# A change to a kernel

A Trainium2 kernel in raw Bass. Each change is traced through the code before it is run; then its result is given, and at the end why.

## The inputs

From the reference program:

~~~python
kernel_name = 'mk_flamingo_gated_d1_seqx_r4_69a3da'
~~~

The reference program's inputs, by name, type and shape:

~~~text
x: float32 [8, 256, 1024]
ctx_4096: float32 [8, 256, 1024]
g_xattn: float32 [1]
g_ffn: float32 [1]
L0_xattn_Wt: float32 [256, 256]
L0_xattn_Wp: float32 [256, 256]
L0_xattn_Wg: float32 [256, 256]
L0_xattn_Wz: float32 [256, 32]
L0_xattn_gn_w: float32 [256]
L0_xattn_gn_b: float32 [256]
L0_ffn_A_w: float32 [512, 1024]
L0_ffn_B_w: float32 [1024, 512]
L0_ffn_Wq_w: float32 [16, 1024]
L0_ffn_keys: float32 [64, 16]
~~~

## The kernel

This version passes the check below. Parts that the changes do not touch are left out, as marked.

~~~python
# ... lines 1 to 6 stand in the diff
    ALU = mybir.AluOpType
    ACT = mybir.ActivationFunctionType
    NB, C, D = x.shape
    P = 128
    T = C // P
    HALF = 512
    NH = D // HALF
    GROUP = Wz.shape[1]
    GPT = P // GROUP
    NN = A_w.shape[0]
    NE, RD = keys.shape
    RANK = NN // NE
    KD = D // P
    KN = NN // P
    ZC = NN + NE
    ZH = ZC // 2
    E0 = ZH // RANK
    E1 = NE - E0
    EPS = 1e-5
    FFN_SCALE = 32 / 16
    TAKEN = -3.0e38
    USES = T * NH
# ... lines 29 to 41 left out
    with ExitStack() as stack:
        def sb(name, shape, dt=f32):
            return stack.enter_context(nc.sbuf_tensor(name, shape, dt))
        def sem(name):
            return stack.enter_context(nc.semaphore(name))
        def sems(name, n):
            return [sem(f"{name}{i}") for i in range(n)]
# ... lines 49 to 52 left out
        Wu_hi, Wu_lo = sb("Wu_hi", [P, T, C], f32r), sb("Wu_lo", [P, T, C], f32r)
        x_sb, c_sb = sb("x_sb", [P, T, D]), sb("c_sb", [P, T, D])
        c_hi, c_lo = sb("c_hi", [P, T, D], f32r), sb("c_lo", [P, T, D], f32r)
        q_hi, q_lo = sb("q_hi", [P, T, D], f32r), sb("q_lo", [P, T, D], f32r)
        ln_sb = sb("ln_sb", [P, T, D])
        uw_sb = sb("uw_sb", [P, T, D])
        xt_sb = sb("xt_sb", [P, T, D])
        res_sb = sb("res_sb", [P, T, D])
        o_sb = sb("o_sb", [P, T, D])
        g_sb = sb("g_sb", [P, 2, HALF])
        hT_hi, hT_lo = sb("hT_hi", [P, T, KD * P], f32r), sb("hT_lo", [P, T, KD * P], f32r)
        zg_sb = sb("zg_sb", [P, T, NN])
# ... lines 65 to 88 stand in the diff
        wt_nat = o_sb[:, 1, 0:half].rearrange("p (t c) -> p t c", t=T)
        wz_nat = o_sb[:, 1, half:half + T * P].rearrange("p (t m) -> p t m", t=T)
        wz_in_rows = o_sb[:, 1, half + T * P:half + T * P + T * GROUP].rearrange("p (t i) -> p t i", t=T)
        wq_nat = zg_sb[0:RD, :, :].rearrange("r t n -> r (t n)")
        keys_nat = g_sb[0:NE, 0, 0:RD]
        wzT = g_sb[:, 1, 0:T * P].rearrange("p (t o) -> p t o", t=T)
        keysT = g_sb[0:RD, 1, T * P:T * P + NE]
        lots = [stage[:, :], res_sb[:, 0, :], res_sb[:, 1, :]]
        N_LOTS = KN + KD // 2
        z_ps = [stack.enter_context(nc.psum_tensor(f"z_ps{i}", [P, HALF], f32)) for i in range(2)]
        t_ps = [stack.enter_context(nc.psum_tensor(f"t_ps{i}", [P, HALF], f32)) for i in range(2)]
        w_ps = [stack.enter_context(nc.psum_tensor(f"w_ps{i}", [P, HALF], f32)) for i in range(4)]
        x_in, c_in, c_in_first, gates_in = sem("x_in"), sem("c_in"), sem("c_in_first"), sem("gates_in")
        wz_in, wt_in = sem("wz_in"), sem("wt_in")
        wp_in, wg_in, keys_in, wq_in, gn_in = sem("wp_in"), sem("wg_in"), sem("keys_in"), sem("wq_in"), sem("gn_in")
        lot_in = sems("lot_in", N_LOTS)
        o_free = sems("o_free", T)
        pool_set, consts, wz_blocks, tanh_done, c_scaled, c_lo_first = (
            sem("pool_set"), sem("consts"), sem("wz_blocks"), sem("tanh_done"), sem("c_scaled"),
            sem("c_lo_first"))
        prep_done, prep_hi, prep_lo = sem("prep_done"), sem("prep_hi"), sem("prep_lo")
        x_var, x_rstd, xt_done, q_done, q_hi_s, q_lo_s = (
            sem("x_var"), sem("x_rstd"), sem("xt_done"), sems("q_done", T), sems("q_hi_s", T), sem("q_lo_s"))
        c_hi_s, c_lo_s = sems("c_hi_s", T), sem("c_lo_s")
        u_done, u_copied = sems("u_done", USES), sems("u_copied", USES)
        g_done, g_copied = sems("g_done", USES), sems("g_copied", USES)
# ... lines 115 to 121 stand in the diff
            sems("z_done", T), sems("max_done", T), sems("exp_done", T), sems("zg_done", T))
        zT_done, zT_hi_s, zT_lo_s = sems("zT_done", T), sems("zT_hi_s", T), sems("zT_lo_s", T)
        out_done, out_added = sems("out_done", USES), sems("out_added", USES)
        dve_step = sem("dve_step")
        stack.enter_context(nc.allow_non_contiguous_dma(reason="norm weights and gates: a few hundred bytes"))
        block = stack.enter_context(nc.Block())
        SMALL = ["wz", "keys", "wu", "router", "wg", "wp"]
# ... lines 129 to 139 left out
        def groups_after_pg(k, i):
            n = after_u[-1] + 2 * k + i
            return [n] if n < n_late else []
# ... lines 143 to 147 left out
        def prep_dest(n):
            kind, i, g = PREP[n]
            ps = prep_bank(n)
# ... lines 151 to 161 left out
            if kind == "router":
                cols = slice(NN, NN + NE)
# ... lines 164 to 171 left out
        def _(sp):
            sp.dma_start(wz_in_rows, Wz.rearrange("(t p) i -> p t i", p=P)).then_inc(wz_in, 16)
            sp.dma_start(wt_nat, Wt.rearrange("(t p) c -> p t c", p=P)).then_inc(wt_in, 16)
            sp.dma_start(c_sb[:, 0, :], sample(c_v, 0)[:, 0, :]).then_inc(c_in_first, 16)
            sp.dma_start(c_sb[:, 1:T, :], sample(c_v, 0)[:, 1:T, :]).then_inc(c_in, 16)
            sp.dma_start(wg_nat, Wg.rearrange("(t p) c -> p t c", p=P)).then_inc(wg_in, 16)
            sp.dma_start(wp_nat, Wp.rearrange("(t p) c -> p t c", p=P)).then_inc(wp_in, 16)
            sp.dma_start(x_sb[:, :, :], sample(x_v, 0)).then_inc(x_in, 16)
            def load_lot(j):
                place = lots[j % len(lots)]
                if j >= len(lots):
                    sp.wait_ge(prep_done, LOT_DONE[j - len(lots)])
                if j < KN:
                    sp.dma_start(place, a_v[j]).then_inc(lot_in[j], 16)
                else:
                    sp.dma_start(place.rearrange("p (t n) -> p t n", t=2), b_v[j - KN]).then_inc(lot_in[j], 16)
            for j in range(len(lots)):
                load_lot(j)
            sp.dma_start(gates[:, 0:1], g_xattn.partition_broadcast(P)).then_inc(gates_in, 16)
            sp.dma_start(gates[:, 1:2], g_ffn.partition_broadcast(P)).then_inc(gates_in, 16)
            sp.dma_start(gnw[:, :], gn_w.rearrange("(t p) -> p t", p=P)).then_inc(gn_in, 16)
            sp.dma_start(gnb[:, :], gn_b.rearrange("(t p) -> p t", p=P)).then_inc(gn_in, 16)
# ... lines 194 to 200 stand in the diff
            def store(b, n):
                for t in range(T):
                    sp.wait_ge(out_added[NH * t + NH - 1], n + 1)
                    sp.dma_start(tile_of(o_v, b, t), o_sb[:, t, :]).then_inc(o_free[t], 16)
            load(1, 1)
            with sp.Fori(0, NB - 2) as b:
                load(b + 2, sp.snap(b + 2))
                store(b, b + 1)
            store(NB - 2, NB - 1)
            for k in range(USES):
                t, h = divmod(k, NH)
                cols = slice(h * HALF, (h + 1) * HALF)
                sp.wait_ge(out_added[k], NB + 1)
                sp.dma_start(o_v[NB - 1, t][:, cols], o_sb[:, t, cols]).then_inc(o_free[t], 16)
            for t in range(T):
                sp.wait_ge(o_free[t], 16 * (NB + NH))
        @block.gpsimd
# ... lines 218 to 224 stand in the diff
                pool.wait_ge(c_hi_s[t], n)
                if t == 0:
                    pool.wait_ge(p_done[USES - 1], prev)
                return pool.tensor_tensor(c_lo[:, t, :], c_sb[:, t, :], c_hi[:, t, :].bitcast(f32), ALU.subtract)
            def x_root(n):
                pool.wait_ge(x_var, n)
                pool.tensor_tensor(x_rs[:, :], x_ve[:, :], minus_half[:, :], ALU.pow).then_inc(x_rstd, 1)
            def query_low(n):
                for t in range(T):
                    pool.wait_ge(q_hi_s[t], n)
                    last = pool.tensor_tensor(q_lo[:, t, :], ln_sb[:, t, :], q_hi[:, t, :].bitcast(f32),
                                              ALU.subtract)
                last.then_inc(q_lo_s, 1)
# ... lines 238 to 247 stand in the diff
            for k in range(USES):
                t, h = divmod(k, NH)
                at = (slice(None), t, slice(h * HALF, (h + 1) * HALF))
# ... lines 251 to 269 stand in the diff
            act.dma_start(wq_nat, Wq).then_inc(wq_in, 16)
            def prep(n):
                src, hi, lo = prep_dest(n)
                act.wait_ge(prep_done, n + 1)
                act.activation(hi, src, ACT.Copy).then_inc(prep_hi, 1)
            def ctx_hi(n, prev):
                if prev is None:
                    act.wait_ge(c_in_first, 16)
                else:
                    act.wait_ge(c_in, act_c_in)
                    act.wait_ge(p_done[USES - 1], prev)
                for t in range(T):
                    if prev is None and t > 0:
                        act.wait_ge(c_in, 16)
                    act.activation(c_hi[:, t, :], c_sb[:, t, :], ACT.Copy).then_inc(c_hi_s[t], 1)
            def query_hi(n):
                for t in range(T):
# ... lines 287 to 301 stand in the diff
                    act.wait_ge(p_reduced[k - 2], n)
                act.activation(g_sb[:, k % 2, :], w_ps[2 * (k % 2)][:, :], ACT.Copy).then_inc(g_copied[k], 1)
            def hT_high(t, n):
                for g in range(2):
                    k = 2 * t + g
                    act.wait_ge(hT_done[k], n)
                    act.activation(hT_hi[:, t, g * HALF:(g + 1) * HALF], t_ps[g][:, :], ACT.Copy)\
                       .then_inc(hT_hi_s[k], 1)
            def zT_high(t, n):
                act.wait_ge(zT_done[t], n)
                act.activation(zT_hi[:, t, :], t_ps[0][:, :], ACT.Copy).then_inc(zT_hi_s[t], 1)
            def exps(t, n):
                act.wait_ge(max_done[t], n)
                act.activation(ex[:, :], sc[:, :], ACT.Exp, bias=neg_max[:, 0:1]).then_inc(exp_done[t], 1)
            def scale_ctx(k):
                t, h = divmod(k, NH)
                at = (slice(None), t, slice(h * HALF, (h + 1) * HALF))
                if k == 0:
                    act.wait_ge(tanh_done, 1)
                act.activation(xt_sb[at], c_sb[at], ACT.Copy, scale=tg[:, 0:1]).then_inc(c_scaled, 1)
            for n in range(n_first - 1):
                prep(n)
# ... lines 324 to 332 stand in the diff
            act.activation(tg[:, :], gates[:, :], ACT.Tanh).then_inc(tanh_done, 1)
            for k in range(USES):
                g_copy(k, 1)
                for i in range(2):
                    for n in groups_after_pg(k, i):
# ... lines 338 to 366 stand in the diff
            exps(1, NB)
            zT_high(1, NB)
        @block.vector
        def _(dve):
            steps = [0]
            def step(instruction):
                instruction.then_inc(dve_step, 1)
                steps[0] += 1
            def settle():
                dve.wait_ge(dve_step, steps[0])
            def fresh_steps():
                settle()
                dve.sem_clear(dve_step)
                steps[0] = 0
            def prep(n):
                src, hi, lo = prep_dest(n)
                dve.wait_ge(prep_hi, n + 1)
                if lo is None:
                    dve.engine_nop().then_inc(prep_lo, 1)
                    return
                last = dve.tensor_tensor(lo, src, hi.bitcast(f32), ALU.subtract)
                if n < n_late:
                    last.then_inc(prep_lo, 1)
                else:
                    last.then_inc(out_added[n - n_late], 1)
            def x_stats(n, n_dma):
                dve.wait_ge(x_in, n_dma)
                for t in range(T):
                    for h in range(NH):
                        step(dve.bn_stats(x_st[:, t, 6 * h:6 * h + 6], x_sb[:, t, h * HALF:(h + 1) * HALF]))
                settle()
                for t in range(T):
                    step(dve.bn_aggr(x_mv[:, t, :], x_st[:, t, :]))
                settle()
                dve.tensor_scalar(x_ve[:, :], x_mv[:, :, 1], EPS, None, ALU.add).then_inc(x_var, 1)
            def x_plus_ctx(n, n_dma):
# ... lines 403 to 420 stand in the diff
                dve.tensor_scalar(neg_max[:, :], top_a[:, 0:1], -1.0, None, ALU.mult).then_inc(max_done[t], 1)
                step(dve.match_replace(sc1[:, :], top_a[:, :], sc[:, :], TAKEN))
                settle()
                step(dve.max(top_b[:, :], sc1[:, :]))
                settle()
                step(dve.match_replace(sc2[:, :], top_b[:, :], sc1[:, :], TAKEN))
                settle()
                dve.wait_ge(exp_done[t], n)
                step(dve.scalar_tensor_tensor(eg[:, :], sc2[:, :], TAKEN, ex[:, :], ALU.is_equal, ALU.mult,
                                              accum_out=g_sum[:, :]))
# ... lines 431 to 440 stand in the diff
                k = 2 * t + g
                at = (slice(None), t, slice(g * HALF, (g + 1) * HALF))
                dve.wait_ge(hT_hi_s[k], n)
                dve.tensor_tensor(hT_lo[at], t_ps[g][:, :], hT_hi[at].bitcast(f32), ALU.subtract)\
                   .then_inc(hT_lo_s[k], 1)
            def hT_low(t, n):
                for g in range(2):
                    hT_low_part(t, g, n)
            def zT_low(t, n):
# ... lines 450 to 466 stand in the diff
                dve.wait_ge(mean_read, n)
                step(dve.tensor_tensor(u_dev[:, :], u_mv[:, :, 0], g_mean[:, :], ALU.subtract))
                settle()
# ... lines 470 to 475 stand in the diff
                dve.wait_ge(g_copied[k], n)
                if h > 0:
                    dve.wait_ge(p_reduced[k - 1], n)
                dve.wait_ge(p_done[k], n)
                dve.tensor_tensor_reduce(out=g_sb[:, k % 2, :], in0=w_ps[2 * (k % 2) + 1][:, :],
                                         in1=g_sb[:, k % 2, :], scale=1.0,
                                         scalar=0.0 if h == 0 else att_half[:, t:t + 1],
                                         op0=ALU.mult, op1=ALU.add, accum_out=into).then_inc(p_reduced[k], 1)
            def slopes(n):
                dve.wait_ge(va_sum, n)
                dve.tensor_copy(va[:, :], t_ps[1][:, 0:2 * T]).then_inc(va_read, 1)
                dve.wait_ge(va_read, n)
                step(dve.scalar_tensor_tensor(a2[:, :], va[:, 0:T], float(GROUP * GROUP), va[:, 0:T],
                                              ALU.mult, ALU.mult))
                step(dve.scalar_tensor_tensor(att[:, :], va[:, 0:T], float(GROUP), gnw_t[:, :],
                                              ALU.mult, ALU.mult))
                settle()
                for t in range(T):
                    last = dve.tensor_scalar(y_ve[:, t:t + 1], a2[:, t:t + 1], va[:, T + t:T + t + 1], EPS,
                                             ALU.mult, ALU.add)
                last.then_inc(y_var, 1)
# ... lines 497 to 535 stand in the diff
                cols = slice(h * HALF, (h + 1) * HALF)
                if h == 0:
                    dve.wait_ge(o_free[t], n_dma)
                if k == 0:
                    dve.wait_ge(res_done, n)
                dve.wait_ge(out_done[k], n)
                dve.scalar_tensor_tensor(o_sb[:, t, cols], w_ps[k][:, :], tg2[:, 0:1], res_sb[:, t, cols],
                                         ALU.mult, ALU.add).then_inc(out_added[k], 1)
# ... lines 544 to 550 left out
            for g in range(GPT):
                rows = slice(g * GROUP, g * GROUP + GROUP)
                last = dve.tensor_copy(wz_nat[rows, :, rows], wz_in_rows[rows, :, :])
            last.then_inc(wz_blocks, 1)
            for n in range(n_first - 1):
                prep(n)
            for t in range(T):
                dve.wait_ge(c_hi_s[t], 1)
                dve.tensor_tensor(c_lo[:, t, :], c_sb[:, t, :], c_hi[:, t, :].bitcast(f32), ALU.subtract)\
                   .then_inc(c_lo_first if t == 0 else c_lo_s, 1)
            prep(n_first - 1)
            x_stats(1, 16)
            for k in range(USES):
                for n in groups_after_u(k):
# ... lines 565 to 576 stand in the diff
            step(dve.tensor_scalar(gnb_t[:, :], gnb[:, :], tg[:, 0:1], None, ALU.mult))
            step(dve.tensor_scalar(tg2[:, :], tg[:, 1:2], FFN_SCALE, None, ALU.mult))
            for k in range(USES):
                if k > 0:
                    for n in groups_after_pg(k, 0):
                        prep(n)
                reduce_pg(k, 1)
                if k == MEANS_AT[0]:
                    group_deviation(1)
# ... lines 586 to 592 stand in the diff
            finish_attention(1, late_groups)
# ... lines 594 to 604 stand in the diff
                for k in range(USES):
                    reduce_pg(k, m)
                    if k == 1:
                        zT_low(1, n)
                finish_attention(m, lambda k: add_out(k, n, n_dma))
# ... lines 610 to 616 stand in the diff
            for k in range(USES):
                add_out(k, NB, 16 * NB)
                if k == 0:
                    zT_low(1, NB)
        @block.tensor
        def _(pe):
            def prep(n):
                kind, i, g = PREP[n]
                ps = prep_bank(n)
                if n >= n_late:
                    k = n - n_late
                    pe.wait_ge(g_copied[USES - 2 + k // 2] if k % 2 == 0 else p_reduced[USES - 2 + k // 2], 1)
                elif n >= 2:
                    pe.wait_ge(prep_lo, n - 1)
                if kind in ("wp", "wg"):
                    nat, arrived = (wp_nat, wp_in) if kind == "wp" else (wg_nat, wg_in)
                    pe.wait_ge(arrived, 16)
                    for o in range(T):
                        for c in range(T):
                            last = pe.transpose(ps[:, c * C + o * P:c * C + o * P + P],
                                                nat[:, o, c * P:c * P + P], ident[:, :])
                elif kind == "wz":
                    pe.wait_ge(wz_blocks, 1)
                    for o in range(T):
                        last = pe.transpose(ps[:, o * P:o * P + P], wz_nat[:, o, :], ident[:, :])
                elif kind == "wu":
                    pe.wait_ge(wt_in, 16)
                    pe.wait_ge(prep_hi, SMALL.index("wz") + 1)
                    for o in range(T):
                        for c in range(T):
                            last = pe.matmul(ps[:, c * C + o * P:c * C + o * P + P],
                                             wt_nat[:, o, c * P:c * P + P], wzT[:, o, :], start=True, stop=True)
                elif kind == "keys":
                    pe.wait_ge(keys_in, 16)
                    last = pe.transpose(ps[0:RD, 0:NE], keys_nat, ident[0:NE, 0:NE])
                elif kind == "router":
                    pe.wait_ge(wq_in, 16)
                    pe.wait_ge(prep_hi, SMALL.index("keys") + 1)
                    for k in range(KD):
                        last = pe.matmul(ps[:, k * NE:k * NE + NE], wq_nat[:, k * P:k * P + P], keysT,
                                         start=True, stop=True)
                elif kind == "a":
                    pe.wait_ge(lot_in[i], 16)
                    for k in range(4):
                        d = (4 * g + k) * P
                        last = pe.transpose(ps[:, k * P:k * P + P], lots[i % len(lots)][:, d:d + P], ident[:, :])
                else:
                    j = KN + i // 2
                    pe.wait_ge(lot_in[j], 16)
                    for k in range(KN):
# ... lines 667 to 686 stand in the diff
                    first = 2 * (k % 2)
                    pe.wait_ge(u_copied[first] if k < 2 else g_copied[k - 2], n)
                    product(w_ps[first][:, :], Wg_hi, Wg_lo, c_hi, c_lo, k, g_done[k])
                    between(k, 0)
                    if k == 0:
                        pe.wait_ge(q_lo_s, n)
                    pe.wait_ge(u_copied[first + 1] if k < 2 else p_reduced[k - 2], n)
                    product(w_ps[first + 1][:, :], Wp_hi, Wp_lo, q_hi, q_lo, k, p_done[k])
                    between(k, 1)
            def group_means(n):
                pe.wait_ge(u_stats, n)
                pe.matmul(t_ps[1][:, 0:T], group_mean[:, :], u_mv[:, :, 0], start=True, stop=True)\
                  .then_inc(mean_sum, 1)
            def group_att_var(n):
                pe.wait_ge(mean_read, n)
                pe.wait_ge(p_reduced[USES - 1], n)
                pe.matmul(t_ps[1][:, 0:2 * T], group_mean[:, :], att_var[:, :], start=True, stop=True)\
# ... lines 704 to 716 stand in the diff
                        pe.wait_ge(hT_lo_s[2 * t + k // 4], n)
                    row = slice(k * P, k * P + P)
                    for h, w in ((hT_hi, A_hi), (hT_hi, A_lo), (hT_lo, A_hi)):
                        for i in range(2):
                            last = pe.matmul(banks[i][:, 0:ZH], h[:, t, row], w[:, k, i * ZH:(i + 1) * ZH],
                                             start=(k == 0 and h is hT_hi and w is A_hi),
                                             stop=(k == KD - 1 and h is hT_lo))
                    if k == 3 and middle:
                        middle()
                last.then_inc(z_done[t], 1)
            def zT(t, n):
                pe.wait_ge(zg_done[t], n)
                for k in range(KN):
                    last = pe.transpose(t_ps[0][:, k * P:k * P + P], zg_sb[:, t, k * P:k * P + P], ident[:, :])
                last.then_inc(zT_done[t], 1)
            def out_product(k, n, middle=None):
                t, h = divmod(k, NH)
                cols = slice(h * HALF, (h + 1) * HALF)
                pe.wait_ge(zT_lo_s[t], n)
                for j in range(KN):
                    row = slice(j * P, j * P + P)
                    for z, w in ((zT_hi, B_hi), (zT_hi, B_lo), (zT_lo, B_hi)):
                        last = pe.matmul(w_ps[k][:, :], z[:, t, row], w[:, j, cols],
                                         start=(j == 0 and z is zT_hi and w is B_hi),
                                         stop=(j == KN - 1 and z is zT_lo))
                    if j == KN // 2 - 1 and middle:
                        middle()
                last.then_inc(out_done[k], 1)
# ... lines 745 to 753 left out
            def prep_after_pg(k, i):
                if (k, i) == MEANS_AT:
                    pe.wait_ge(prep_lo, groups_after_pg(2, 0)[-1] + 1)
# ... lines 757 to 759 left out
                for n in groups_after_pg(k, i):
                    prep(n)
            pg_products(1, prep_after_pg)
            pe.wait_ge(prep_lo, n_late)
# ... lines 764 to 775 stand in the diff
                pe.wait_ge(zg_done[0], n)
                z_product(1, n)
                pe.wait_ge(hT_lo_s[3], n)
                group_means(m)
                def between(k, i):
                    if (k, i) == (2, 0):
                        pe.wait_ge(zT_lo_s[0], n)
                        zT(1, n)
                pg_products(m, between)
                pe.wait_ge(g_copied[2], m)
                out_product(0, n, lambda: group_att_var(m))
# ... lines 787 to 808 stand in the diff
                pe.wait_ge(hT_lo_s[2], NB)
                zT(0, NB)
            z_product(1, NB, first_gated, banks=w_ps[NH:USES])
            for k in range(NH):
                pe.wait_ge(out_added[k], NB)
                out_product(k, NB, (lambda: zT(1, NB)) if k == 1 else None)
            for k in range(NH, USES):
# ... lines 816 to 833 left out
~~~

## The check

Each version is built for the chip and then run in the instruction-level simulator with its race detector on. The run must end, and the outputs must be finite and agree with the reference within bounds. A version can fail by a data race, a semaphore race, a deadlock, NaN or inf, wrong values, a read of memory that it has not written, or a refusal by the build. The simulator fills memory that was never written with NaN and refuses most reads of bytes that still belong to an earlier tile.

## Change 1, to the kernel above

~~~diff
--- before.py
+++ after.py
@@ -1,6 +1,7 @@
 import concourse.bass as bass
 from concourse import mybir
 from contextlib import ExitStack
+import math
 def flamingo_block(nc, x, ctx, g_xattn, g_ffn, Wt, Wp, Wg, Wz, gn_w, gn_b, A_w, B_w, Wq, keys, out):
     f32 = mybir.dt.float32
     f32r = mybir.dt.float32r
@@ -65,24 +66,25 @@
         zT_hi, zT_lo = sb("zT_hi", [P, T, KN * P], f32r), sb("zT_lo", [P, T, KN * P], f32r)
         stage = sb("stage", [P, D])
         ident, group_mean = sb("ident", [P, P]), sb("group_mean", [P, P])
-        minus_half = sb("minus_half", [P, T])
+        minus_half, minus_mean, eps = sb("minus_half", [P, T]), sb("minus_mean", [P, T]), sb("eps", [P, T])
         gates, tg, tg2 = sb("gates", [P, 2]), sb("tg", [P, 2]), sb("tg2", [P, 1])
         gnw, gnb = sb("gnw", [P, T]), sb("gnb", [P, T])
         gnw_t, gnb_t = sb("gnw_t", [P, T]), sb("gnb_t", [P, T])
         x_st, x_mv = sb("x_st", [P, T, NH * 6]), sb("x_mv", [P, T, 2])
         x_ve, x_rs = sb("x_ve", [P, T]), sb("x_rs", [P, T])
         u_st, u_mv = sb("u_st", [P, T, NH * 6]), sb("u_mv", [P, T, 2])
-        w_st, w_mv = sb("w_st", [P, T, NH * 6]), sb("w_mv", [P, T, 2])
+        xt_sum, neg_xt, neg_u = sb("xt_sum", [P, T]), sb("neg_xt", [P, T]), sb("neg_u", [P, T])
+        w_sq, kappa0 = sb("w_sq", [P, T]), sb("kappa0", [P, T])
         w_ve, w_rs = sb("w_ve", [P, T]), sb("w_rs", [P, T])
         g_mean, u_dev = sb("g_mean", [P, T]), sb("u_dev", [P, T])
         att_half, att_var = sb("att_half", [P, T]), sb("att_var", [P, 2 * T])
         va, att, a2 = sb("va", [P, 2 * T]), sb("att", [P, T]), sb("a2", [P, T])
         y_ve, y_rs = sb("y_ve", [P, T]), sb("y_rs", [P, T])
-        slope, shift = sb("slope", [P, T]), sb("shift", [P, T])
+        slope, kappa = sb("slope", [P, T]), sb("kappa", [P, T])
         sc, sc1, sc2 = sb("sc", [P, NE]), sb("sc1", [P, NE]), sb("sc2", [P, NE])
         top_a, top_b, neg_max = sb("top_a", [P, 8]), sb("top_b", [P, 8]), sb("neg_max", [P, 1])
         ex, eg = sb("ex", [P, NE]), sb("eg", [P, NE])
-        g_sum, g_rec = sb("g_sum", [P, 1]), sb("g_rec", [P, 1])
+        g_sum, g_rec, g_scale = sb("g_sum", [P, 1]), sb("g_rec", [P, 1]), sb("g_scale", [P, 1])
         half = T * C
         wp_nat = o_sb[:, 0, 0:half].rearrange("p (t c) -> p t c", t=T)
         wg_nat = o_sb[:, 0, half:2 * half].rearrange("p (t c) -> p t c", t=T)
@@ -115,7 +117,9 @@
         p_done, p_reduced = sems("p_done", USES), sems("p_reduced", USES)
         u_stats, mean_sum, mean_read = sem("u_stats"), sem("mean_sum"), sem("mean_read")
         va_sum, va_read, y_var, y_rstd = sem("va_sum"), sem("va_read"), sem("y_var"), sem("y_rstd")
-        w_var, w_rstd, h_done = sems("w_var", T), sems("w_rstd", T), sems("h_done", 2 * T)
+        xt_summed, xt_mid, u_mean, pool_step = sem("xt_summed"), sem("xt_mid"), sems("u_mean", T), sem("pool_step")
+        w_done, w_squared, w_rstd = sems("w_done", T), sem("w_squared"), sem("w_rstd")
+        kappa_done = sem("kappa_done")
         hT_done, hT_hi_s, hT_lo_s = sems("hT_done", 2 * T), sems("hT_hi_s", 2 * T), sems("hT_lo_s", 2 * T)
         res_done = sem("res_done")
         z_done, max_done, exp_done, zg_done = (
@@ -194,7 +198,8 @@
             for j in range(len(lots), N_LOTS):
                 load_lot(j)
             def load(b, n_prev):
-                sp.wait_ge(xt_done, n_prev)
+                sp.wait_ge(xt_summed, n_prev)
+                sp.wait_ge(q_done[T - 1], n_prev)
                 sp.wait_ge(c_lo_s, n_prev)
                 sp.dma_start(x_sb[:, :, :], sample(x_v, b)).then_inc(x_in, 16)
                 sp.dma_start(c_sb[:, :, :], sample(c_v, b)).then_inc(c_in, 16)
@@ -218,7 +223,9 @@
         def _(pool):
             pool.memset(ident[:, :], 0.0).then_inc(pool_set, 1)
             pool.memset(minus_half[:, :], -0.5).then_inc(pool_set, 1)
-            pool.wait_ge(pool_set, 2)
+            pool.memset(minus_mean[:, :], -1.0 / D).then_inc(pool_set, 1)
+            pool.memset(eps[:, :], EPS).then_inc(pool_set, 1)
+            pool.wait_ge(pool_set, 4)
             pool.affine_select(out=ident[:, :], in_=ident[:, :], compare_op=ALU.not_equal, fill=1.0,
                                base=0, pattern=[[-1, P]], channel_multiplier=1).then_inc(consts, 1)
             def ctx_low(t, n, prev):
@@ -238,10 +245,20 @@
             def y_root(n):
                 pool.wait_ge(y_var, n)
                 pool.tensor_tensor(y_rs[:, :], y_ve[:, :], minus_half[:, :], ALU.pow).then_inc(y_rstd, 1)
-            def w_root(t, n):
-                pool.wait_ge(w_var[t], n)
-                pool.tensor_tensor(w_rs[:, t:t + 1], w_ve[:, t:t + 1], minus_half[:, t:t + 1],
-                                   ALU.pow).then_inc(w_rstd[t], 1)
+            def xt_center(n):
+                pool.wait_ge(xt_summed, n)
+                pool.tensor_tensor(neg_xt[:, :], xt_sum[:, :], minus_mean[:, :], ALU.mult).then_inc(pool_step, 1)
+                pool.wait_ge(pool_step, 1)
+                for t in range(T):
+                    last = pool.tensor_scalar(xt_sb[:, t, :], xt_sb[:, t, :], 1.0, neg_xt[:, t:t + 1],
+                                              ALU.mult, ALU.add)
+                last.then_inc(xt_mid, 1)
+            def w_root(n):
+                pool.wait_ge(w_squared, T * n if isinstance(n, int) else pool_w_squared)
+                pool.tensor_tensor(w_ve[:, :], w_sq[:, :], eps[:, :], ALU.add).then_inc(pool_step, 1)
+                pool.wait_ge(pool_step, 2)
+                pool.tensor_tensor(w_rs[:, :], w_ve[:, :], minus_half[:, :], ALU.pow).then_inc(w_rstd, 1)
+                pool.sem_clear(pool_step)
             x_root(1)
             query_low(1)
             pool.wait_ge(x_in, 16)
@@ -251,19 +268,20 @@
                 pool.wait_ge(c_scaled, k + 1)
                 last = pool.tensor_tensor(xt_sb[at], xt_sb[at], x_sb[at], ALU.add)
             last.then_inc(xt_done, 1)
+            xt_center(1)
             y_root(1)
-            w_root(0, 1)
             def next_attention(n, m):
                 ctx_low(0, m, n)
-                w_root(1, n)
+                w_root(n)
+                x_root(m)
                 ctx_low(1, m, n).then_inc(c_lo_s, 1)
-                x_root(m)
+                xt_center(m)
                 query_low(m)
                 y_root(m)
-                w_root(0, m)
             with pool.Fori(0, NB - 1) as b:
+                pool_w_squared = pool.snap(T * b + T)
                 next_attention(pool.snap(b + 1), pool.snap(b + 2))
-            w_root(1, NB)
+            w_root(NB)
         @block.scalar
         def _(act):
             act.dma_start(keys_nat, keys).then_inc(keys_in, 16)
@@ -287,15 +305,22 @@
                     act.wait_ge(q_done[t], n)
                     act.activation(q_hi[:, t, :], ln_sb[:, t, :], ACT.Copy).then_inc(q_hi_s[t], 1)
             def residual(n):
-                act.wait_ge(h_done[2 * T - 1], n)
+                act.wait_ge(kappa_done, n)
                 act.wait_ge(out_added[USES - 1], n)
                 for t in range(T):
-                    last = act.activation(res_sb[:, t, :], uw_sb[:, t, :], ACT.Identity, bias=shift[:, t:t + 1])
+                    last = act.activation(res_sb[:, t, :], uw_sb[:, t, :], ACT.Identity, bias=kappa[:, t:t + 1])
                 last.then_inc(res_done, 1)
+            def w_square(t, n):
+                act.wait_ge(w_done[t], n)
+                act.wait_ge(p_done[USES - 1], n)
+                act.activation(q_hi[:, t, :], uw_sb[:, t, :], ACT.Square, scale=1.0 / math.sqrt(D),
+                               accum_out=w_sq[:, t:t + 1]).then_inc(w_squared, 1)
             def u_copy(k, n):
                 t, h = divmod(k, NH)
                 act.wait_ge(u_done[k], n)
-                act.activation(uw_sb[:, t, h * HALF:(h + 1) * HALF], w_ps[k][:, :], ACT.Copy).then_inc(u_copied[k], 1)
+                act.wait_ge(u_mean[t], n)
+                act.activation(uw_sb[:, t, h * HALF:(h + 1) * HALF], w_ps[k][:, :], ACT.Identity,
+                               bias=neg_u[:, t:t + 1]).then_inc(u_copied[k], 1)
             def g_copy(k, n):
                 act.wait_ge(g_done[k], n)
                 if k >= 2:
@@ -324,9 +349,11 @@
             ctx_hi(1, None)
             prep(n_first - 1)
             for k in range(USES):
-                u_copy(k, 1)
                 for n in groups_after_u(k):
                     prep(n)
+                if k % NH == NH - 1:
+                    for j in range(k - NH + 1, k + 1):
+                        u_copy(j, 1)
                 if k == 1:
                     query_hi(1)
             act.wait_ge(gates_in, 32)
@@ -338,29 +365,38 @@
                         prep(n)
                     if k < NH:
                         scale_ctx(2 * k + i)
+            act.wait_ge(xt_done, 1)
+            for t in range(T):
+                last = act.activation(hT_hi[:, t, :], xt_sb[:, t, :], ACT.Copy, accum_out=xt_sum[:, t:t + 1])
+            last.then_inc(xt_summed, 1)
             for n in range(n_late, len(PREP)):
                 prep(n)
-            hT_high(0, 1)
+            for t in range(T):
+                w_square(t, 1)
+                hT_high(t, 1)
             def ffn_and_next(n, m):
                 ctx_hi(m, n)
                 residual(n)
-                hT_high(1, n)
                 exps(0, n)
+                act.wait_ge(hT_done[2 * T - 1], n)
                 act.wait_ge(res_done, n)
-                for k in range(USES):
+                for k in range(NH):
+                    u_copy(k, m)
+                query_hi(m)
+                for k in range(NH, USES):
                     u_copy(k, m)
                 zT_high(0, n)
-                query_hi(m)
                 exps(1, n)
                 for k in range(USES):
                     g_copy(k, m)
                     if k == 2:
                         zT_high(1, n)
-                hT_high(0, m)
+                for t in range(T):
+                    w_square(t, m)
+                    hT_high(t, m)
             with act.Fori(0, NB - 1) as b:
                 act_c_in = act.snap(16 * b + 32)
                 ffn_and_next(act.snap(b + 1), act.snap(b + 2))
-            hT_high(1, NB)
             residual(NB)
             exps(0, NB)
             zT_high(0, NB)
@@ -403,18 +439,19 @@
                 dve.wait_ge(c_in, n_dma)
                 for t in range(T):
                     last = dve.scalar_tensor_tensor(xt_sb[:, t, :], c_sb[:, t, :], tg[:, 0:1], x_sb[:, t, :],
-                                                    ALU.mult, ALU.add)
-                last.then_inc(xt_done, 1)
+                                                    ALU.mult, ALU.add, accum_out=xt_sum[:, t:t + 1])
+                last.then_inc(xt_summed, 1)
             def query(n, prev):
                 dve.wait_ge(x_rstd, n)
                 if prev is not None:
-                    dve.wait_ge(hT_done[2 * T - 1], prev)
+                    dve.wait_ge(q_lo_s, prev)
                 for t in range(T):
                     dve.tensor_scalar(ln_sb[:, t, :], x_sb[:, t, :], x_mv[:, t, 0:1], x_rs[:, t:t + 1],
                                       ALU.subtract, ALU.mult).then_inc(q_done[t], 1)
             def gate(t, n, banks=z_ps):
+                dve.wait_ge(w_rstd, n)
                 dve.wait_ge(z_done[t], n)
-                step(dve.tensor_copy(sc[:, :], banks[1][:, ZH - NE:ZH]))
+                step(dve.tensor_scalar(sc[:, :], banks[1][:, ZH - NE:ZH], w_rs[:, t:t + 1], None, ALU.mult))
                 settle()
                 step(dve.max(top_a[:, :], sc[:, :]))
                 settle()
@@ -431,10 +468,12 @@
                 settle()
                 step(dve.reciprocal(g_rec[:, :], g_sum[:, :]))
                 settle()
+                step(dve.tensor_tensor(g_scale[:, :], g_rec[:, :], w_rs[:, t:t + 1], ALU.mult))
+                settle()
                 for i, (e, k) in enumerate(((0, E0), (E0, E1))):
                     last = dve.scalar_tensor_tensor(
                         zg_sb[:, t, e * RANK:(e + k) * RANK].rearrange("p (e r) -> p e r", r=RANK),
-                        banks[i][:, 0:k * RANK].rearrange("p (e r) -> p e r", r=RANK), g_rec[:, :],
+                        banks[i][:, 0:k * RANK].rearrange("p (e r) -> p e r", r=RANK), g_scale[:, :],
                         eg[:, e:e + k].unsqueeze(2).to_broadcast([P, k, RANK]), ALU.mult, ALU.mult)
                 last.then_inc(zg_done[t], 1)
             def hT_low_part(t, g, n):
@@ -450,17 +489,17 @@
                 dve.wait_ge(zT_hi_s[t], n)
                 dve.tensor_tensor(zT_lo[:, t, :], t_ps[0][:, :], zT_hi[:, t, :].bitcast(f32), ALU.subtract)\
                    .then_inc(zT_lo_s[t], 1)
-            def u_statistics(n, halfway=lambda: None):
-                for k in range(USES):
-                    if k == NH:
-                        halfway()
-                    t, h = divmod(k, NH)
-                    dve.wait_ge(u_copied[k], n)
-                    step(dve.bn_stats(u_st[:, t, 6 * h:6 * h + 6], uw_sb[:, t, h * HALF:(h + 1) * HALF]))
-                settle()
-                for t in range(T):
-                    last = dve.bn_aggr(u_mv[:, t, :], u_st[:, t, :])
-                last.then_inc(u_stats, 1)
+            def u_statistics(t, n):
+                for h in range(NH):
+                    k = NH * t + h
+                    dve.wait_ge(u_done[k], n)
+                    step(dve.bn_stats(u_st[:, t, 6 * h:6 * h + 6], w_ps[k][:, :]))
+                settle()
+                step(dve.bn_aggr(u_mv[:, t, :], u_st[:, t, :]))
+                settle()
+                dve.tensor_scalar(neg_u[:, t:t + 1], u_mv[:, t, 0:1], -1.0, None, ALU.mult).then_inc(u_mean[t], 1)
+                if t == T - 1:
+                    dve.engine_nop().then_inc(u_stats, 1)
             def group_deviation(n):
                 dve.wait_ge(mean_sum, n)
                 dve.tensor_copy(g_mean[:, :], t_ps[1][:, 0:T]).then_inc(mean_read, 1)
@@ -470,6 +509,8 @@
                 step(dve.tensor_tensor(a2[:, :], u_dev[:, :], u_dev[:, :], ALU.mult))
                 settle()
                 step(dve.tensor_tensor(att_var[:, T:2 * T], a2[:, :], u_mv[:, :, 1], ALU.add))
+                dve.wait_ge(xt_mid, n)
+                step(dve.tensor_tensor(kappa0[:, :], gnb_t[:, :], neg_xt[:, :], ALU.subtract))
             def reduce_pg(k, n):
                 t, h = divmod(k, NH)
                 into = att_half[:, t:t + 1] if h == 0 else att_var[:, t:t + 1]
@@ -497,39 +538,25 @@
                 dve.wait_ge(y_rstd, n)
                 step(dve.tensor_tensor(slope[:, :], att[:, :], y_rs[:, :], ALU.mult))
                 settle()
-            def w_tile(t, meanwhile=None):
-                step(dve.scalar_tensor_tensor(uw_sb[:, t, :], uw_sb[:, t, :], slope[:, t:t + 1], xt_sb[:, t, :],
-                                              ALU.mult, ALU.add))
-                settle()
-                for h in range(NH):
-                    if meanwhile:
-                        meanwhile(h)
-                    step(dve.bn_stats(w_st[:, t, 6 * h:6 * h + 6], uw_sb[:, t, h * HALF:(h + 1) * HALF]))
-                settle()
-                step(dve.bn_aggr(w_mv[:, t, :], w_st[:, t, :]))
-                settle()
-                dve.tensor_scalar(w_ve[:, t:t + 1], w_mv[:, t, 1:2], EPS, None, ALU.add).then_inc(w_var[t], 1)
-            def shifts():
-                step(dve.tensor_tensor(shift[:, :], g_mean[:, :], slope[:, :], ALU.mult))
-                settle()
-                step(dve.tensor_tensor(shift[:, :], gnb_t[:, :], shift[:, :], ALU.subtract))
-            def h_tile(t, n):
-                dve.wait_ge(w_rstd[t], n)
-                dve.wait_ge(q_lo_s, n)
-                for h in range(NH):
-                    cols = slice(h * HALF, (h + 1) * HALF)
-                    dve.tensor_scalar(ln_sb[:, t, cols], uw_sb[:, t, cols], w_mv[:, t, 0:1], w_rs[:, t:t + 1],
-                                      ALU.subtract, ALU.mult).then_inc(h_done[NH * t + h], 1)
+            def w_tile(t, n):
+                for k in range(NH * t, NH * t + NH):
+                    dve.wait_ge(u_copied[k], n)
+                dve.scalar_tensor_tensor(uw_sb[:, t, :], uw_sb[:, t, :], slope[:, t:t + 1], xt_sb[:, t, :],
+                                         ALU.mult, ALU.add).then_inc(w_done[t], 1)
+            def offsets():
+                step(dve.tensor_tensor(kappa[:, :], u_dev[:, :], slope[:, :], ALU.mult))
+                settle()
+                dve.tensor_tensor(kappa[:, :], kappa[:, :], kappa0[:, :], ALU.add).then_inc(kappa_done, 1)
             def finish_attention(n, add=lambda k: None):
                 slopes(n)
-                w_tile(0)
-                shifts()
+                for t in range(T):
+                    w_tile(t, n)
+                offsets()
                 add(0)
-                h_tile(0, n)
                 add(1)
-                w_tile(1, lambda g: hT_low_part(0, g, n))
+                hT_low(0, n)
                 add(2)
-                h_tile(1, n)
+                hT_low(1, n)
                 add(3)
             def add_out(k, n, n_dma):
                 t, h = divmod(k, NH)
@@ -565,12 +592,12 @@
                     prep(n)
                 if k == 0:
                     query(1, None)
-            for n in groups_after_pg(0, 0):
-                prep(n)
-            def second_group():
-                for n in groups_after_pg(0, 1):
+                if k == NH - 1:
+                    u_statistics(0, 1)
+            u_statistics(T - 1, 1)
+            for i in range(2):
+                for n in groups_after_pg(0, i):
                     prep(n)
-            u_statistics(1, second_group)
             dve.wait_ge(gn_in, 32)
             dve.wait_ge(tanh_done, 1)
             step(dve.tensor_scalar(gnw_t[:, :], gnw[:, :], tg[:, 0:1], None, ALU.mult))
@@ -586,7 +613,6 @@
                 if k > 0:
                     for n in groups_after_pg(k, 1):
                         prep(n)
-            dve.wait_ge(xt_done, 1)
             def late_groups(k):
                 for n in {2: range(n_late, len(PREP) - 1), 3: [len(PREP) - 1]}.get(k, []):
                     prep(n)
@@ -594,11 +620,11 @@
             fresh_steps()
             def ffn_and_next(n, m, n_dma, m_dma):
                 x_stats(m, m_dma)
-                hT_low(1, n)
+                x_plus_ctx(m, m_dma)
                 gate(0, n)
+                u_statistics(0, m)
                 query(m, n)
-                x_plus_ctx(m, m_dma)
-                u_statistics(m)
+                u_statistics(1, m)
                 zT_low(0, n)
                 gate(1, n)
                 group_deviation(m)
@@ -610,7 +636,6 @@
                 fresh_steps()
             with dve.Fori(0, NB - 1) as b:
                 ffn_and_next(dve.snap(b + 1), dve.snap(b + 2), dve.snap(16 * b + 16), dve.snap(16 * b + 32))
-            hT_low(1, NB)
             gate(0, NB)
             zT_low(0, NB)
             gate(1, NB, w_ps[NH:USES])
@@ -667,20 +692,22 @@
                         at = (i % 2) * NN + k * P
                         last = pe.transpose(ps[:, k * P:k * P + P], lots[j % len(lots)][:, at:at + P], ident[:, :])
                 last.then_inc(prep_done, 1)
-            def product(ps, w_hi, w_lo, v_hi, v_lo, k, ins, second_tile=None):
+            def product(ps, w_hi, w_lo, v_hi, v_lo, k, ins, lows=None):
                 t, h = divmod(k, NH)
                 rows, cols = slice(t * P, t * P + P), slice(h * HALF, (h + 1) * HALF)
-                passes = [(w, v, c) for c in range(T) for w, v in ((w_hi, v_hi), (w_hi, v_lo), (w_lo, v_hi))]
+                passes = [(w, v_hi, c) for c in range(T) for w in (w_hi, w_lo)] + [(w_hi, v_lo, c) for c in range(T)]
                 for i, (w, v, c) in enumerate(passes):
-                    if second_tile and i == len(passes) // T:
-                        second_tile()
+                    if lows and v is v_lo:
+                        lows(c)
                     last = pe.matmul(ps, w[:, c, rows], v[:, c, cols], start=(i == 0), stop=(i == len(passes) - 1))
                 last.then_inc(ins, 1)
             def u_product_first(between):
-                pe.wait_ge(c_lo_first, 1)
+                def lows(c):
+                    pe.wait_ge(c_lo_first if c == 0 else c_lo_s, 1)
+                for t in range(T):
+                    pe.wait_ge(c_hi_s[t], 1)
                 for k in range(USES):
-                    product(w_ps[k][:, :], Wu_hi, Wu_lo, c_hi, c_lo, k, u_done[k],
-                            (lambda: pe.wait_ge(c_lo_s, 1)) if k == 0 else None)
+                    product(w_ps[k][:, :], Wu_hi, Wu_lo, c_hi, c_lo, k, u_done[k], lows if k == 0 else None)
                     between(k)
             def pg_products(n, between):
                 for k in range(USES):
@@ -704,13 +731,16 @@
                   .then_inc(va_sum, 1)
             def hT(t, n):
                 for g in range(2):
-                    pe.wait_ge(h_done[2 * t + g], n)
+                    if g == 0:
+                        pe.wait_ge(w_done[t], n)
+                        if t > 0:
+                            pe.wait_ge(hT_lo_s[0], n)
+                    else:
+                        pe.wait_ge(va_read if t == 0 else hT_lo_s[1], n)
                     for k in range(4):
                         d = (4 * g + k) * P
-                        last = pe.transpose(t_ps[g][:, k * P:k * P + P], ln_sb[:, t, d:d + P], ident[:, :])
+                        last = pe.transpose(t_ps[g][:, k * P:k * P + P], uw_sb[:, t, d:d + P], ident[:, :])
                     last.then_inc(hT_done[2 * t + g], 1)
-                    if g == 0:
-                        pe.wait_ge(va_read if t == 0 else hT_lo_s[1], n)
             def z_product(t, n, middle=None, banks=z_ps):
                 for k in range(KD):
                     if k % 4 == 0:
@@ -764,12 +794,10 @@
             group_att_var(1)
             for n in range(n_late, len(PREP)):
                 prep(n)
-            hT(0, 1)
+            for t in range(T):
+                hT(t, 1)
             def ffn_and_next(n, m):
-                def second_tile():
-                    pe.wait_ge(hT_lo_s[0], n)
-                    hT(1, n)
-                z_product(0, n, second_tile)
+                z_product(0, n)
                 u_product_next(n, m)
                 pe.wait_ge(hT_lo_s[2], n)
                 zT(0, n)
@@ -787,22 +815,19 @@
                 pe.wait_ge(p_reduced[2], m)
                 out_product(1, n)
                 pe.wait_ge(g_copied[3], m)
-                out_product(2, n)
-                pe.wait_ge(zT_lo_s[1], n)
-                hT(0, m)
+                out_product(2, n, lambda: hT(0, m))
                 pe.wait_ge(p_reduced[3], m)
-                out_product(3, n)
+                out_product(3, n, lambda: hT(1, m))
             def u_product_next(n, m):
-                pe.wait_ge(c_lo_s, m)
+                for t in range(T):
+                    pe.wait_ge(c_hi_s[t], m)
                 for k in range(USES):
                     pe.wait_ge(out_added[k], n)
-                    product(w_ps[k][:, :], Wu_hi, Wu_lo, c_hi, c_lo, k, u_done[k])
+                    product(w_ps[k][:, :], Wu_hi, Wu_lo, c_hi, c_lo, k, u_done[k],
+                            (lambda c: pe.wait_ge(c_lo_s, m)) if k == 0 else None)
             with pe.Fori(0, NB - 1) as b:
                 ffn_and_next(pe.snap(b + 1), pe.snap(b + 2))
-            def last_second_tile():
-                pe.wait_ge(hT_lo_s[0], NB)
-                hT(1, NB)
-            z_product(0, NB, last_second_tile)
+            z_product(0, NB)
             for k in range(NH, USES):
                 pe.wait_ge(out_added[k], NB)
             def first_gated():
~~~

### Trace

**Step 1. Hunks in order.**
- `import math`.
- Buffers: `w_st`, `w_mv`, `shift` go; `minus_mean`, `eps`, `xt_sum`, `neg_xt`, `neg_u`, `w_sq`, `kappa0`, `kappa`, `g_scale` come.
- Semaphores: `w_var`, `h_done` go; `xt_summed`, `xt_mid`, `u_mean`, `pool_step`, `w_done`, `w_squared`, `kappa_done` come.
- SP: `load` waits `xt_summed`, `q_done[T-1]`, `c_lo_s`.
- Pool: two memsets, `xt_center`, one `w_root` per sample.
- ACT: `w_square` into `q_hi`; centred `u_copy`; a first sum through `hT_hi`.
- DVE: statistics from `w_ps`, gate scaled by `w_rs`, new `w_tile`/`offsets`, reordered loop.
- PE: low context passes last, `hT` from `uw_sb`, both `hT` tiles inside `out_product`.

**Step 2. Space and names.** T=2, NH=2. The removed tensors hold 24+4+2 words per partition; the added ones hold 17. The word count shrinks. The semaphores total about 119 of the 256 on the core, of which some are reserved. `w_rstd` is now a single semaphore, and its users `w_root` and `gate` use it unindexed.

**Step 3. Algebra.** `uw = (u-mu)*slope + (xt-mx)` has row mean zero, so `w_sq = sum(w^2)/D` is the variance. The old residual is `u*slope + xt + gnb_t - g_mean*slope`; the difference is `u_dev*slope + mx + gnb_t`. `kappa0 = gnb_t - neg_xt` with `neg_xt = -sum/D` gives exactly that. The row scale `w_rs` moves through the linear product; `sc` gets it, and `g_scale` gets it once.

**Step 4. Pool counts.** `xt_center(1)` raises `pool_step` to 1, `w_root` to 2, then clears. Each loop trip begins with `pool_step` 1, clears in `w_root`, and raises it again in `xt_center(m)`. Both increments have been waited for before the clear. `pool_w_squared = T*b+T`: b=0 gives 2, b=1 gives 4, and the tail gives 2*NB. ACT increments twice per sample, so the counts agree. The memsets are covered by `wait_ge(pool_set, 4)`.

**Step 5. Can SP overwrite `x_sb` or `c_sb` early?** In the loop, `x_plus_ctx` and `query` are the last DVE readers, covered by `xt_summed` and `q_done[1]`. For sample 1, Pool reads `x_sb`, then `xt_done`, then ACT's `wait_ge(xt_done, 1)` and `xt_summed`. ACT's context reads precede the same increment, and `c_lo_s` covers the low part. Ordered.

**Step 6. Scratch writes.** `w_square` writes `q_hi` after `p_done[USES-1]`, and PE reached that only after `q_lo_s`, so Pool's reads are over too. The sum pass writes `hT_hi` before any use; `hT_high` rewrites it after `hT_done`, which follows `xt_summed` through `xt_mid` and `w_done`. `ln_sb` is now read only by `query_hi` and `query_low`, so `wait_ge(q_lo_s, prev)` suffices.

**Step 7. Small tensors across samples.** Does `offsets` for m overwrite `kappa` while `residual(n)` reads it? `w_tile` waits `u_copied` at m, which ACT gives only after `wait_ge(res_done, n)`. `neg_u` rewrite: DVE waited `u_copied` of the sample before. `xt_sum` rewrite: DVE waited `xt_mid`; `neg_xt` rewrite: Pool waits `xt_summed` at m, which DVE raises after its `kappa0` read and its `xt_mid` wait. `w_sq` rewrite: `w_done` at m follows a gate that waited `w_rstd` at n. `w_rs` rewrite: it needs `w_squared` 2m, after both gates. `u_mv`: `mean_sum` was waited for. All closed.

**Step 8. `uw_sb`.** `u_copy(m)` overwrites what PE transposes; ACT's `wait_ge(hT_done[2 * T - 1], n)` precedes it. The residual is before it with `res_done`.

**Step 9. PSUM.** DVE reads `w_ps[k]` in `bn_stats`, ACT reads the same bank in `u_copy`. The PSUM page of the Trainium skill says that even two readers of one bank and quadrant collide. `u_mean[t]` is raised after `settle`, and ACT waits for it. PE rewrites the bank after `u_copied`. `hT(0,m)` writes `t_ps[0]` inside `out_product(2)`, which began with `zT_lo_s[1]`; `t_ps[1]` waits `va_read`. `hT(1,m)` waits `hT_lo_s[0]`, then `[1]`.

**Step 10. Loop deadlock?** DVE in `finish_attention(m)`: `add(0)`, `add(1)` need out products 0 and 1, already issued by PE. `hT_low(0)` needs the first half of `out_product(2)` and ACT's `w_square(0)`. PE's `hT(1,m)` in `out_product(3)` needs that low, given before `add(2)`. `add(3)` needs `out_done[3]`, whose middle needs only `w_done[1]` and tile 0 lows. At the trip start: ACT `ctx_hi(m)`, Pool `ctx_low(0)`, `w_root(n)`, then DVE `gate(0)`; `x_root(m)` needs only `x_stats(m)`, issued before the gate. No cycle.

**Step 11. Preamble deadlock?** `group_deviation(1)` now waits `xt_mid`, which needs ACT past its whole `g_copy`/`prep` loop. If `MEANS_AT[0]` is 2, DVE stops before the (2,1) low. Of DVE's lows, PE's (3,0) prep needs only that of (2,0). A (3,1) prep would need the low of (2,1), and ACT would wait for it: a cycle, if that group exists. `after_u` and `n_late` are in left-out lines. The printed parts suggest PREP has 6+8+8=22 entries, four of them late (one per `out_added`), so 18 early. The guard `return [n] if n < n_late else []` has work only if `after_u[-1]+7` reaches 18, and then (3,1) is empty. If `MEANS_AT[0]` is 3, DVE has already done (2,1). The remaining ACT copies need `p_reduced[1]`, already given. Probably no cycle, though unprinted lines decide it.

**Step 12. First u product.** `Wu_lo` is now read in pass 2, before `c_lo_first`, which used to imply DVE's earlier preps. The new waits on `c_hi_s` imply only ACT's. PE's own `prep` waits (`prep_lo, n - 1`) may cover entry 2, depending on `n_first`; PE's lines around this call are left out. It stays a possible race.

**Step 13. Legality.** ACT reads PSUM with an SBUF bias; Pool touches only SBUF; each DVE instruction has at most one PSUM tensor input. Pool reads `neg_xt` after `wait_ge(pool_step, 1)`.

**Step 14. Weighing.** Nothing printed fails. The riskiest places are the `xt_mid` wait of step 11, closed by the guard's implied emptiness, and the `Wu_lo` read of step 12, left to hidden waits. Among possible failures, a race on `Wu_lo` or a preamble hang would come first. The forecast is that the version will pass.

Verdict before the run: it passes the check (chance of passing: 73 in 100).

### Result

The version failed with a data race.

~~~text
RaceCondition: Single-core race (core 0)
READ(Wu_lo) without proper synchronization with prior op WRITE(Wu_lo) which is DVE instruction #13, but this READ is only synchronized with DVE instructions through #12.
Prior Instruction I-406 : DVE TensorTensor wait:S[prep_hi]>=3 out=[dt.float32r@Wu_lo_set:[[512, 128], [1, 512]]] in=[dt.float32@t_ps0_set:[[512, 128], [1, 512]], dt.float32@Wu_hi_set:[[512, 128], [1, 512]]] op=AluOpType.subtract  update:S[prep_lo]++1
Current Instruction I-792 :  PE Matmult out=[dt.float32@w_ps0_set:[[512, 128], [1, 512]]] in=[dt.float32r@c_hi_set:[[2048, 128], [1, 512]], dt.float32r@Wu_lo_set:[[512, 128], [1, 128]]] start_tensor_calc=False stop_tensor_calc=False tile_size=(128, 128) tile_position=(0, 0) 
~~~

## Trying a fix

Step 12 found this fault: I-406 waits `prep_hi>=3`, so it is DVE's low of entry 2, `wu`, raising `prep_lo` to 3. PE's I-792 reads `Wu_lo` synchronized only through DVE #12, while the write is #13. PE must wait for that count before the first product.

~~~diff
--- before.py
+++ after.py
@@ -703,4 +703,5 @@
                 last.then_inc(ins, 1)
             def u_product_first(between):
+                pe.wait_ge(prep_lo, SMALL.index("wu") + 1)
                 def lows(c):
                     pe.wait_ge(c_lo_first if c == 0 else c_lo_s, 1)
~~~

The wait counts `wu`'s own low, so every `Wu_lo` read follows its write while the context lows stay last. ACT and DVE issue that entry without needing a u product, so no cycle appears, and later `prep_lo` increments follow the counted ones on DVE. No count or space changes. The remaining risk is a hidden fault, chiefly the preamble's `xt_mid` wait of step 11, which rests on left-out lines. Chance of passing: 84 in 100.

The patched version passed the check.

The pass confirms that the missing order on `Wu_lo` was the only fault the check found; the patched version was not run on a chip. The patch cures it and keeps the context lows last. It gives up little: PE may start its first product only after the low of `wu`, although its first pass reads `Wu_hi`. The wait could also stand ahead of the first `w_lo` pass. The hang weighed in step 11 did not occur.

## Why change 1 failed

The rule comes from the Trainium skill's architecture page: engines run independently and synchronize only through semaphores, so a wait orders only writes that come before the increment it counts, on the signalling engine and on the engines that it had itself waited for.

In the passing kernel `pe.wait_ge(c_lo_first, 1)` stood before every pass. DVE raises it after its loop `for n in range(n_first - 1)`, so it covered the write too, with `n_first` likely 4. A chip could otherwise multiply by stale `Wu_lo`; whether its timing would expose that is not run.

The trace in hindsight. Step 12 found the right read and the lost implication of `c_lo_first`, then left it at "may cover entry 2, depending on `n_first`". The printed `pe.wait_ge(prep_lo, n - 1)` gives the count: among PE's preparation waits, value 3 is first reached in `prep(4)`, so PE would need five preparations before the product.

The old order narrows `n_first`. It read `w_lo` for the first tile under `c_lo_first` alone. If `wu` were the entry left for DVE's `prep(n_first - 1)`, after the `c_lo` writes, that signal would not have covered it. The passing kernel thus points to at least four entries, and with four the last PE wait is for 2.

Step 14's "Nothing printed fails" set that open race aside in favour of a pass. The patched version leaves the lines weighed in step 11 alone and still ends, so that wait closes no cycle.

To carry over. When a wait is moved later or passes are reordered, list every earlier write that the wait also covered, on the signalling engine and on the engines that it had itself waited for, and find for each operand now read before it a wait whose count reaches that write.
